# Longer attention-only lead-in, with retimed tile statistics, weight prefetch, ternary pacing and output tail

A Trainium2 kernel in raw Bass for eight cores, reviewed for correctness before it was run.

## The reference

~~~python
import numpy as np
import jax
import jax.numpy as jnp
def _softmax(x, axis=-1):
    return jax.nn.softmax(x, axis=axis)
def _gelu(x):
    return jax.nn.gelu(x, approximate=True)
def _silu(x):
    return jax.nn.silu(x)
def _sigmoid(x):
    return jax.nn.sigmoid(x)
def _layernorm(x, axis=-1, eps=1e-5):
    m = jnp.mean(x, axis=axis, keepdims=True)
    v = jnp.var(x, axis=axis, keepdims=True)
    return (x - m) / jnp.sqrt(v + eps)
def _scatter_add(tgt, idx, src, axis=0):
    return tgt.at[idx].add(src)
def _segment_sum(src, seg, n):
    return jax.ops.segment_sum(src, seg, n)
kernel_name = 'mk_prb_d1_jaxref_1024_69aaa1'
def setup_inputs(seed: int = 0):
    np.random.seed(seed)
    _w = jnp.asarray
    def _L0_attn_setup():
        import jax, jax.numpy as jnp
        import numpy as np
        B, T, E, H = (8, 2048, 1024, 1024)
        _LN_EPS = 0.001
        def _ln(x, g, b):
            mu = jnp.mean(x, axis=-1, keepdims=True)
            var = jnp.var(x, axis=-1, keepdims=True)
            return (x - mu) * jax.lax.rsqrt(var + _LN_EPS) * g + b
        def _time_shift(x):
            return jnp.pad(x[:, :-1], ((0, 0), (1, 0), (0, 0)))
        def _wkv(k, v, w, u):
            Bk, Tk, Hk = k.shape
            def step(carry, kv_t):
                aa, bb, pp = carry
                kt, vt = kv_t
                ww = u + kt
                q = jnp.maximum(pp, ww)
                e1 = jnp.exp(pp - q)
                e2 = jnp.exp(ww - q)
                out = (e1 * aa + e2 * vt) / (e1 * bb + e2)
                ww2 = pp + w
                q2 = jnp.maximum(ww2, kt)
                e1b = jnp.exp(ww2 - q2)
                e2b = jnp.exp(kt - q2)
                return ((e1b * aa + e2b * vt, e1b * bb + e2b, q2), out)
            init = (jnp.zeros((Bk, Hk), k.dtype), jnp.zeros((Bk, Hk), k.dtype), jnp.full((Bk, Hk), -1e+38, k.dtype))
            kT = jnp.swapaxes(k, 0, 1)
            vT = jnp.swapaxes(v, 0, 1)
            _, outs = jax.lax.scan(step, init, (kT, vT))
            return jnp.swapaxes(outs, 0, 1)
        key = jax.random.key(seed)
        ks = jax.random.split(key, 20)
        def glorot(k, shape):
            lim = np.sqrt(6.0 / (shape[0] + shape[1]))
            return jax.random.uniform(k, shape, jnp.float32, -lim, lim)
        return {'inputs': jax.random.normal(ks[0], (B, T, E), jnp.float32), 'ln1_g': jnp.ones((E,), jnp.float32), 'ln1_b': jnp.zeros((E,), jnp.float32), 'ln2_g': jnp.ones((E,), jnp.float32), 'ln2_b': jnp.zeros((E,), jnp.float32), 'tm_mix_k': jax.random.uniform(ks[1], (E,), jnp.float32, 0.0, 2.0 / E), 'tm_mix_v': jax.random.uniform(ks[2], (E,), jnp.float32, 0.0, 2.0 / E), 'tm_mix_r': jax.random.uniform(ks[3], (E,), jnp.float32, 0.0, (2.0 / E) ** 0.5), 'tm_Wk': glorot(ks[4], (E, H)), 'tm_Wv': glorot(ks[5], (E, H)), 'tm_Wr': glorot(ks[6], (E, H)), 'time_decay': jax.random.uniform(ks[7], (H,), jnp.float32, 0.0, 0.5), 'time_first': jax.random.uniform(ks[8], (H,), jnp.float32, 0.0, 0.05), 'Wo': glorot(ks[9], (H, E)), 'cm_mix_k': jax.random.uniform(ks[10], (E,), jnp.float32, 0.0, 2.0 / E), 'cm_mix_r': jax.random.uniform(ks[11], (E,), jnp.float32, 0.0, 2.0 / E), 'cm_Wk': glorot(ks[12], (E, 4 * H)), 'cm_Wv': glorot(ks[13], (4 * H, E)), 'cm_Wr': glorot(ks[14], (E, E))}
    _L0_attn_in = _L0_attn_setup()
    def _L0_ffn_setup():
        import jax, jax.numpy as jnp
        import numpy as np
        EMB = 1024
        FF = 4 * EMB
        def _ternary(w):
            scale = jnp.maximum(jnp.mean(jnp.abs(w)), 1e-08)
            w_t = jnp.clip(jnp.round(w / scale), -1.0, 1.0)
            return w + jax.lax.stop_gradient(w_t - w)
        key = jax.random.key(seed)
        kx, k1, k2, kb1, kb2 = jax.random.split(key, 5)
        x = jax.random.normal(kx, (4, 2048, EMB), dtype=jnp.float32)
        lim1 = 1.0 / np.sqrt(EMB)
        lim2 = 1.0 / np.sqrt(FF)
        W1 = jax.random.uniform(k1, (FF, EMB), jnp.float32, -lim1, lim1)
        b1 = jax.random.uniform(kb1, (FF,), jnp.float32, -lim1, lim1)
        W2 = jax.random.uniform(k2, (EMB, FF), jnp.float32, -lim2, lim2)
        b2 = jax.random.uniform(kb2, (EMB,), jnp.float32, -lim2, lim2)
        return {'x': x, 'W1': W1, 'b1': b1, 'W2': W2, 'b2': b2}
    _L0_ffn_in = _L0_ffn_setup()
    _d = {
        "L0_attn_inputs": _L0_attn_in["inputs"],
        "L0_attn_ln1_g": _L0_attn_in["ln1_g"],
        "L0_attn_ln1_b": _L0_attn_in["ln1_b"],
        "L0_attn_ln2_g": _L0_attn_in["ln2_g"],
        "L0_attn_ln2_b": _L0_attn_in["ln2_b"],
        "L0_attn_tm_mix_k": _L0_attn_in["tm_mix_k"],
        "L0_attn_tm_mix_v": _L0_attn_in["tm_mix_v"],
        "L0_attn_tm_mix_r": _L0_attn_in["tm_mix_r"],
        "L0_attn_tm_Wk": _L0_attn_in["tm_Wk"],
        "L0_attn_tm_Wv": _L0_attn_in["tm_Wv"],
        "L0_attn_tm_Wr": _L0_attn_in["tm_Wr"],
        "L0_attn_time_decay": _L0_attn_in["time_decay"],
        "L0_attn_time_first": _L0_attn_in["time_first"],
        "L0_attn_Wo": _L0_attn_in["Wo"],
        "L0_attn_cm_mix_k": _L0_attn_in["cm_mix_k"],
        "L0_attn_cm_mix_r": _L0_attn_in["cm_mix_r"],
        "L0_attn_cm_Wk": _L0_attn_in["cm_Wk"],
        "L0_attn_cm_Wv": _L0_attn_in["cm_Wv"],
        "L0_attn_cm_Wr": _L0_attn_in["cm_Wr"],
        "L0_ffn_W1": _L0_ffn_in["W1"],
        "L0_ffn_b1": _L0_ffn_in["b1"],
        "L0_ffn_W2": _L0_ffn_in["W2"],
        "L0_ffn_b2": _L0_ffn_in["b2"],
    }
    _x0 = _d["L0_attn_inputs"]
    _d["L0_attn_inputs"] = jax.random.normal(jax.random.fold_in(jax.random.key(seed), 1), (8, 8192, 1024), dtype=_x0.dtype)
    del _x0
    return _d
def reference(L0_attn_inputs, L0_attn_ln1_g, L0_attn_ln1_b, L0_attn_ln2_g, L0_attn_ln2_b, L0_attn_tm_mix_k, L0_attn_tm_mix_v, L0_attn_tm_mix_r, L0_attn_tm_Wk, L0_attn_tm_Wv, L0_attn_tm_Wr, L0_attn_time_decay, L0_attn_time_first, L0_attn_Wo, L0_attn_cm_mix_k, L0_attn_cm_mix_r, L0_attn_cm_Wk, L0_attn_cm_Wv, L0_attn_cm_Wr, L0_ffn_W1, L0_ffn_b1, L0_ffn_W2, L0_ffn_b2):
    def _L0_attn_ref(inputs, ln1_g, ln1_b, ln2_g, ln2_b, tm_mix_k, tm_mix_v, tm_mix_r, tm_Wk, tm_Wv, tm_Wr, time_decay, time_first, Wo, cm_mix_k, cm_mix_r, cm_Wk, cm_Wv, cm_Wr):
        import jax, jax.numpy as jnp
        import numpy as np
        B, T, E, H = (8, 2048, 1024, 1024)
        _LN_EPS = 0.001
        def _ln(x, g, b):
            mu = jnp.mean(x, axis=-1, keepdims=True)
            var = jnp.var(x, axis=-1, keepdims=True)
            return (x - mu) * jax.lax.rsqrt(var + _LN_EPS) * g + b
        def _time_shift(x):
            return jnp.pad(x[:, :-1], ((0, 0), (1, 0), (0, 0)))
        def _wkv(k, v, w, u):
            Bk, Tk, Hk = k.shape
            def step(carry, kv_t):
                aa, bb, pp = carry
                kt, vt = kv_t
                ww = u + kt
                q = jnp.maximum(pp, ww)
                e1 = jnp.exp(pp - q)
                e2 = jnp.exp(ww - q)
                out = (e1 * aa + e2 * vt) / (e1 * bb + e2)
                ww2 = pp + w
                q2 = jnp.maximum(ww2, kt)
                e1b = jnp.exp(ww2 - q2)
                e2b = jnp.exp(kt - q2)
                return ((e1b * aa + e2b * vt, e1b * bb + e2b, q2), out)
            init = (jnp.zeros((Bk, Hk), k.dtype), jnp.zeros((Bk, Hk), k.dtype), jnp.full((Bk, Hk), -1e+38, k.dtype))
            kT = jnp.swapaxes(k, 0, 1)
            vT = jnp.swapaxes(v, 0, 1)
            _, outs = jax.lax.scan(step, init, (kT, vT))
            return jnp.swapaxes(outs, 0, 1)
        x = inputs
        h = _ln(x, ln1_g, ln1_b)
        h1 = _time_shift(h)
        xk = h * tm_mix_k + h1 * (1.0 - tm_mix_k)
        xv = h * tm_mix_v + h1 * (1.0 - tm_mix_v)
        xr = h * tm_mix_r + h1 * (1.0 - tm_mix_r)
        k = xk @ tm_Wk
        v = xv @ tm_Wv
        r = xr @ tm_Wr
        wkv = _wkv(k, v, -jnp.exp(time_decay), time_first)
        x = x + jax.nn.sigmoid(r) * wkv @ Wo
        h = _ln(x, ln2_g, ln2_b)
        h1 = _time_shift(h)
        xk = h * cm_mix_k + h1 * (1.0 - cm_mix_k)
        xr = h * cm_mix_r + h1 * (1.0 - cm_mix_r)
        kc = jnp.square(jax.nn.relu(xk @ cm_Wk))
        rc = jax.nn.sigmoid(xr @ cm_Wr)
        x = x + rc * (kc @ cm_Wv)
        return x
    def _L0_ffn_ref(x, W1, b1, W2, b2):
        import jax, jax.numpy as jnp
        import numpy as np
        EMB = 1024
        FF = 4 * EMB
        def _ternary(w):
            scale = jnp.maximum(jnp.mean(jnp.abs(w)), 1e-08)
            w_t = jnp.clip(jnp.round(w / scale), -1.0, 1.0)
            return w + jax.lax.stop_gradient(w_t - w)
        h = jnp.einsum('bsd,fd->bsf', x, _ternary(W1)) + b1
        h = jax.nn.gelu(h, approximate=False)
        out = jnp.einsum('bsf,df->bsd', h, _ternary(W2)) + b2
        return out
    x = L0_attn_inputs
    xn = _layernorm(x, axis=-1)
    x = x + _L0_attn_ref(xn, L0_attn_ln1_g, L0_attn_ln1_b, L0_attn_ln2_g, L0_attn_ln2_b, L0_attn_tm_mix_k, L0_attn_tm_mix_v, L0_attn_tm_mix_r, L0_attn_tm_Wk, L0_attn_tm_Wv, L0_attn_tm_Wr, L0_attn_time_decay, L0_attn_time_first, L0_attn_Wo, L0_attn_cm_mix_k, L0_attn_cm_mix_r, L0_attn_cm_Wk, L0_attn_cm_Wv, L0_attn_cm_Wr) + _L0_ffn_ref(xn, L0_ffn_W1, L0_ffn_b1, L0_ffn_W2, L0_ffn_b2)
    return x
~~~

## The kernel before

This version passed the check below.

Parts that the change does not touch are left out, as marked.

~~~python
import itertools
import numpy as np
from collections import defaultdict
from contextlib import ExitStack
import concourse.bass as bass
import concourse.mybir as mybir
from concourse.bass_utils import run_bass_kernel_spmd
F32 = mybir.dt.float32
BF16 = mybir.dt.bfloat16
I8 = mybir.dt.int8
AF = mybir.ActivationFunctionType
ALU = mybir.AluOpType
AX = mybir.AxisListType.X
E = 1024
FF = 4096
EC = E // 128
FC = FF // 128
NT = 512
T_TOTAL = 8192
N_CORES = 8
LN0_EPS = 1e-5
LN_EPS = 1e-3
ENGS = ("tensor", "vector", "scalar", "sync", "gpsimd")
LAG = 4
NB_RING = 7
NB_EARLY = 4
BLOCK_NS = 1740.0
SUM_NS = 4200.0
WRITE1_NS = 5800.0
WRITE2_NS = 5400.0
LATE = 5
HOME = {("wkvr", g): ("six", g - 2) for g in range(2, 7)}
HOME[("wkvr", 7)] = ("xr2", 0)
HOME.update({("cwk", 2 * i): ("tin", i) for i in range(3)})
HOME.update({("cwv", 2 * (EC - LATE) + i): ("tin", i) for i in range(3)})
HOME.update({("cwk", 2 * i - 1): ("four", i) for i in range(1, 8)})
class Streams:
    OWN = {"tensor": "T", "vector": "V", "scalar": "S"}
    def __init__(self):
        self.ops = {k: [] for k in ENGS}
        self.count = defaultdict(int)
        self.seen = {k: defaultdict(int) for k in ENGS}
    def put(self, eng, fn, waits=(), sem="own", by=1):
        ws = []
        for tok in waits:
            if tok is None:
                continue
            s, v = tok
            if v > self.seen[eng][s]:
                self.seen[eng][s] = v
                ws.append((s, v))
        if sem == "own":
            sem = self.OWN.get(eng)
        if sem is not None:
            self.count[sem] += by
        self.ops[eng].append((ws, fn, sem, by))
        return (sem, self.count[sem]) if sem is not None else None
class Lanes:
    def __init__(self):
# ... lines 60 to 75 left out
    def pump(self):
        while self.budget > 0:
# ... lines 78 to 86 left out
            else:
                self.budget -= got
    def drain(self, lane, until=lambda: False):
        while lane in self.lanes and not until():
            ahead = next((x for x in self.lanes if x is not lane and x[0] < lane[0]), None)
# ... lines 92 to 110 left out
def build_program(t_total=T_TOTAL):
    n_tiles = t_total // NT
    nc = bass.Bass("TRN2", target_bir_lowering=False, dynamic_dma_scratch_size=4096)
    xS = nc.dram_tensor("xS", [n_tiles, 128, EC * NT], F32, kind="ExternalInput").ap()
    outS = nc.dram_tensor("outS", [n_tiles, 128, EC * NT], F32, kind="ExternalOutput").ap()
    xnS = nc.dram_tensor("xnS", [n_tiles, 128, EC * NT], BF16, kind="Internal").ap()
    resS = nc.dram_tensor("resS", [n_tiles, 128, EC * NT], F32, kind="Internal").ap()
    ROWS = {"wkvr": 8, "wo": 4, "cwr": 8, "cwk": 16, "cwv": 16, "w1t": 16, "w2t": 16}
    COLS = {"wkvr": 3072, "wo": 2048, "cwr": 1024, "cwk": 2048, "cwv": 2048,
            "w1t": 2048, "w2t": 2048}
    wdram, zdram = {}, {}
    for w in ROWS:
        wdram[w] = nc.dram_tensor(w, [ROWS[w] * 128, COLS[w]], F32, kind="ExternalInput").ap()
        zdram[w] = nc.dram_tensor("z" + w, [ROWS[w] * 128, COLS[w]], BF16, kind="Internal").ap()
    VEC = {"g1": EC, "b1v": EC, "g2": EC, "b2v": EC, "mk": EC, "mv": EC,
# ... lines 126 to 128 left out
    vdram = nc.dram_tensor("vecs", [128, n_vec], F32, kind="ExternalInput").ap()
    ctx = ExitStack()
    enter = ctx.enter_context
    def S(name, shape, dt=F32):
        return enter(nc.sbuf_tensor(name, shape, dt))
# ... lines 134 to 153 left out
    xn = [S(f"xn{i}", [128, EC * NT], BF16) for i in range(2)]
    xk = S("xk", [128, EC * NT], BF16)
    xv = S("xv", [128, EC * NT], BF16)
    xr = S("xr", [128, EC * NT], BF16)
    xk2 = S("xk2", [128, EC * NT], BF16)
    xr2 = S("xr2", [128, EC * NT], BF16)
# ... lines 160 to 162 left out
    SS = S("SS", [128, 2, NT])
    ND = S("ND", [128, 2, NT])
    ER = S("ER", [128, NT])
    GG = S("GG", [128, LATE * NT], BF16)
    TT = S("TT", [128, 3, 2 * NT])
    sq = TT.bitcast(BF16)
    hp = [S(f"hp{i}", [128, 2, NT + 1], BF16) for i in range(2)]
    MM = S("MM", [128, NT])
    R0 = S("R0", [128, NT])
    R01 = S("R01", [128, NT])
    R2 = S("R2", [128, NT])
    RC = [S(f"RC{i}", [128, NT]) for i in range(2)]
    RO = [S(f"RO{i}", [128, NT]) for i in range(3)]
    XC = [S(f"XC{i}", [128, NT]) for i in range(2)]
    ringA = [S(f"ra{i}", [128, 3072], BF16) for i in range(2)]
    ringB = [S(f"rb{i}", [128, 2048], BF16) for i in range(NB_RING)]
    ringC = [S(f"rc{i}", [128, 1024], BF16) for i in range(2)]
    tin = [ringB[NB_EARLY + i].bitcast(F32) for i in range(3)]
    tq = S("tq", [128, 1024], I8)
    tout = [t.bitcast(BF16) for t in XC]
    pb = [enter(nc.psum_tensor(f"pb{i}", [128, NT], F32)) for i in range(8)]
    semnames = (["T", "V", "S", "CONST", "X", "XP0", "XP1", "XP2", "XP3", "XNF"]
                + [f"A{i}" for i in range(2)] + [f"B{i}" for i in range(NB_RING)]
                + [f"C{i}" for i in range(2)]
                + [f"{u}{k}{i}" for u in "GW" for k, n in (("A", 2), ("B", NB_EARLY), ("C", 2)) for i in range(n)]
                + ["XN0", "XN1"] + [f"RL{i}" for i in range(3)] + [f"RS{i}" for i in range(3)]
                + ["XC0", "XC1", "TI0", "TI1", "TI2", "TO0", "TO1"]
                + [f"{u}X{w}{r}" for u in "GW" for w, r in HOME])
    sems = {nm: enter(nc.semaphore("sem_" + nm)) for nm in semnames}
    st = Streams()
    ln = Lanes()
    def DVE(fn, *waits):
        return st.put("vector", fn, waits)
    def ACT(fn, *waits):
        return st.put("scalar", fn, waits)
    def PE(fn, waits=(), inc=True):
        return st.put("tensor", fn, waits, sem="own" if inc else None)
    def dma(eng, sem, out, in_, *waits):
        return st.put(eng, lambda e: e.dma_start(out=out, in_=in_), waits, sem=sem, by=16)
    def ck(t, c):
        return t[:, c * NT:(c + 1) * NT]
    def pair(t, p):
# ... lines 205 to 207 left out
    tk = {}
    bank_free = [[] for _ in range(8)]
    tk["const"] = dma("scalar", "CONST", vecs[:], vdram)
    x_in = {0: [dma("sync", f"XP{p}", x[:, p * 1024:(p + 1) * 1024], xS[0][:, p * 1024:(p + 1) * 1024])
                for p in range(4)]}
    for t, val in [(mean_f, 1.0 / E), (hlast, 0.0), (h2last, 0.0), (carry, 0.0)] + \
            [(t, v) for v, t in cst.items()]:
        z = DVE(lambda v, t=t, val=val: v.memset(t[:], val))
    tk["init"] = DVE(lambda v: v.memset(carry[:, :, 0:1], -1.0e38), z)
    a = ACT(lambda s: s.activation(out=wdec[:], in_=cv["td"], func=AF.Exp), tk["const"], tk["init"])
    tk["wd0"] = DVE(lambda v: v.tensor_scalar_mul(out=wdec[:], in0=wdec[:], scalar1=-1.0), a)
    a = DVE(lambda v: v.tensor_add(cuw[:], wdec[:], cv["tf"]), tk["wd0"], tk["const"])
    tk["cuw"] = ACT(lambda s: s.activation(out=cuw[:], in_=cuw[:], func=AF.Exp), a)
    class Ring:
        def __init__(self, name, slots):
# ... lines 223 to 227 left out
    RING = {"wkvr": rA, "cwr": rC}
    zready = {}
    prepared = {}
    plan = {"A": [("wkvr", g) for g in range(2)],
            "B": [("wo", r) for r in range(4)] + [("cwk", r) for r in range(16) if ("cwk", r) not in HOME]
            + [("cwv", r) for r in range(2 * (EC - LATE))],
            "C": [("cwr", c) for c in [*range(EC - LATE, EC), *range(EC - LATE)]]}
    def prepare(ring):
        w, row = plan[ring.name].pop(0)
        i = ring.at % ring.n
        ring.at += 1
        ring.held += 1
        slot = ring.slots[i]
        rows = slice(row * 128, (row + 1) * 128)
        ready = dma("gpsimd", f"G{ring.name}{i}", slot[:], wdram[w][rows, :], *ring.free[i], *x_in[0])
        back = dma("sync", f"W{ring.name}{i}", zdram[w][rows, :], slot[:], ready)
        zready[(w, row)] = [back]
        prepared[(w, row)] = (slot, ready, ring, i, back)
    home_free = {}
    big_back = {}
    def prepare_home(w, row):
        kind, i = HOME[(w, row)]
        if kind == "tin":
            slot, users = ringB[NB_EARLY + i][:], [("tin", i)]
        elif kind == "xr2":
            slot, users = xr2[:, 0:3072], []
        elif kind == "six":
            slot, users = big[:, 3072 * i:3072 * (i + 1)], []
        else:
            slot = big[:, 2048 * i:2048 * (i + 1)]
            users = [("six", j) for j in range(5) if 3072 * j < 2048 * (i + 1) and 2048 * i < 3072 * (j + 1)]
        rows = slice(row * 128, (row + 1) * 128)
        ready = dma("gpsimd", f"GX{w}{row}", slot, wdram[w][rows, :], *x_in[0],
                    *[tok for u in users for tok in home_free.get(u, ())])
        back = dma("sync", f"WX{w}{row}", zdram[w][rows, :], slot, ready)
        zready[(w, row)] = [back]
        prepared[(w, row)] = (slot, ready, None, (kind, i), back)
        if kind == "four":
            big_back[i] = [back]
    def refill(*rings):
        for ring in rings:
            while plan[ring.name] and ring.held < ring.n:
                prepare(ring)
    ahead = {}
    def fetch(w, row):
        if (w, row) in prepared:
            return prepared.pop((w, row))
        if (w, row) in ahead:
            return ahead.pop((w, row))
        ring = RING.get(w, rB)
        assert ring.held < ring.n
        i = ring.at % ring.n
        ring.at += 1
        ring.held += 1
        slot = ring.slots[i]
        rows = slice(row * 128, (row + 1) * 128)
        sem = f"{ring.name}{i}"
        while len(zready.get((w, row), ())) < (2 if w in ("w1t", "w2t") else 1):
            ln.hurry()
        ready = dma("sync", sem, slot[:], zdram[w][rows, :], *ring.free[i], *zready[(w, row)])
        return slot, ready, ring, i, None
    def prefetch(w, row):
        ahead[(w, row)] = fetch(w, row)
    def release(unit, tok):
        ring, i, back = unit[2:]
        if ring is None:
            home_free[i] = [tok, back]
            return
        ring.free[i] = [tok, back]
        ring.held -= 1
        refill(ring)
    def block(bank, slot, col, rhs, start, stop, *waits):
        w = list(waits)
        if start:
            w += bank_free[bank]
        tok = None
        for k in range(8):
            tok = PE(lambda t, k=k: t.matmul(pb[bank][:], slot[:, col + k * 128:col + (k + 1) * 128],
                                             rhs[k], start=start and k == 0, stop=stop and k == 7),
                     w if k == 0 else (), inc=k == 7)
        return tok
    def rounds(jobs, parts):
        done = {}
        for at, (ks, ready) in enumerate(parts):
            for bank, slot, col, rhs, loaded in jobs:
                for k in ks:
                    w = [ready] if k == ks[0] else []
                    if at == 0 and k == ks[0]:
                        w += [loaded, *bank_free[bank]]
                    tok = PE(lambda t, bank=bank, slot=slot, col=col, rhs=rhs, k=k: t.matmul(
                        pb[bank][:], slot[:, col + k * 128:col + (k + 1) * 128], rhs[k], start=k == 0, stop=k == 7),
                        w, inc=k == 7)
                done[bank] = tok
# ... lines 321 to 327 left out
    big_free = [[] for _ in range(4)]
    def chunk_sums(total, parts, ready, *free):
        tok = DVE(lambda v: v.tensor_add(total, parts[0], parts[1]), ready, *free)
        yield 1220.0
        for part in parts[2:]:
            tok = DVE(lambda v, part=part: v.tensor_add(total, total, part), tok, ready)
            yield 1220.0
        tk["summed"] = DVE(lambda v: v.tensor_add(total[:, 0:NT], total[:, 0:NT], total[:, NT:2 * NT]), tok)
        yield 750.0
    def sum_partitions(total):
        bk = short_bank()
        tok = PE(lambda t: t.matmul(pb[bk][:], mean_f[:], total[:, 0:NT], start=True, stop=True),
                 [tk["summed"], *bank_free[bk]])
        ln.pos += 900.0
        return bk, tok
    def ln0_scales(j, bk2, t6):
        for r, key, scale, eps in ((R01, "rstd", 1.0 + LN_EPS, LN0_EPS * LN_EPS), (R0, "rstd0", 1.0, LN0_EPS)):
            a1 = ACT(lambda s_, r=r, scale=scale, eps=eps: s_.activation(
                out=r[:], in_=pb[bk2][:], func=AF.Ln, scale=scale, bias=eps),
                t6, tk.get("ln0_done"), tk.get("norm_done"))
            tk[f"{key}{j}"] = ACT(lambda s_, r=r: s_.activation(out=r[:], in_=r[:], func=AF.Exp, scale=-0.5), a1)
        bank_free[bk2] = [a1]
    def ln0_direct(j):
        if j < 2:
            bk = short_bank()
            for c in range(EC):
                t5 = PE(lambda t, c=c: t.matmul(pb[bk][:], mean_f[:], ck(x, c), start=c == 0, stop=c == EC - 1),
                        [tk["init"], x_in[j][c // 2], *(bank_free[bk] if c == 0 else ())], inc=c == EC - 1)
            ln.pos += 8000.0
        else:
            while tk.get("kvr_tile", -1) < j - 1:
                yield -1500.0
            total = xr.bitcast(F32)[:, 0:1024]
            yield from chunk_sums(total, [x[:, p * 1024:(p + 1) * 1024] for p in range(4)], x_in[j][0], tk["kvr_done"])
            yield -2500.0
            bk, t5 = sum_partitions(total)
        m0 = ACT(lambda s: s.activation(out=R0[:], in_=pb[bk][:], func=AF.Copy), t5, tk.get("norm_done"))
        bank_free[bk] = [m0]
        yield -2500.0
        d = []
        for p in range(4):
            d.append(DVE(lambda v, p=p: v.tensor_sub(pair(x, p), pair(x, p), twice(R0)), m0))
            yield 1220.0
        tk[f"centred{j}"] = d[-1]
        while j and tk.get("kvr_tile", -1) < j - 1:
            yield -1500.0
        for p in range(4):
            s = ACT(lambda s_, p=p: s_.activation(out=xk[:, p * 1024:(p + 1) * 1024], in_=x[:, p * 1024:(p + 1) * 1024],
                                                  func=AF.Square), d[p], tk.get("kvr_done"))
        yield -4500.0
        bk2 = short_bank()
        for c in range(EC):
            t6 = PE(lambda t, c=c: t.matmul(pb[bk2][:], mean_bf, ck(xk, c), start=c == 0, stop=c == EC - 1),
                    [s, *bank_free[bk2]] if c == 0 else (), inc=c == EC - 1)
        ln.pos += BLOCK_NS
        ln0_scales(j, bk2, t6)
    def ln0_stats(j):
        a0, b0 = TT[:, 0, :], TT[:, 1, :]
        t1 = DVE(lambda v: v.tensor_add(a0, x[:, 0:1024], x[:, 1024:2048]), *x_in[j][:2],
                 tk.get("sq_free"))
        yield 1220.0
        t2 = DVE(lambda v: v.tensor_add(b0, x[:, 2048:3072], x[:, 3072:4096]), *x_in[j][2:])
        yield 1220.0
        t3 = DVE(lambda v: v.tensor_add(a0, a0, b0), t1, t2)
        yield 1300.0
        t4 = DVE(lambda v: v.tensor_add(TT[:, 0, 0:NT], TT[:, 0, 0:NT], TT[:, 0, NT:2 * NT]), t3)
        yield 750.0
        yield -2500.0
        bk = short_bank()
        t5 = PE(lambda t: t.matmul(pb[bk][:], mean_f[:], TT[:, 0, 0:NT], start=True, stop=True),
                [t4, *bank_free[bk]])
        ln.pos += 900.0
        m0 = ACT(lambda s: s.activation(out=MM[:], in_=pb[bk][:], func=AF.Copy),
                 t5, tk.get("d_done"), tk.get("ln2_done"))
        bank_free[bk] = [m0]
        yield -2500.0
        d = []
# ... lines 405 to 409 left out
        for p in range(4):
            s = ACT(lambda s_, p=p: s_.activation(out=sq[:].rearrange("q a n -> q (a n)")[:, p * 1024:(p + 1) * 1024],
                                                  in_=x[:, p * 1024:(p + 1) * 1024], func=AF.Square), d[p], t5)
        yield -4500.0
        sqv = sq[:].rearrange("q a n -> q (a n)")
        yield from chunk_sums(TT[:, 2, :], [sqv[:, p * 1024:(p + 1) * 1024] for p in range(4)], s, tk.get("mixed"))
        yield -2500.0
        bk2, t6 = sum_partitions(TT[:, 2, :])
        tk["sq_free"] = t6
        ln0_scales(j, bk2, t6)
    hp_free = [None, None]
    tt_free = [None, None]
    hp_at = {"n": 0}
    def shift_mix(src_tok, p, gname, bname, last, src):
# ... lines 424 to 433 left out
        return h, i, a2
    def mix(h, i, ready, p, outs, first):
        tc = TT[:, 2, :].rearrange("q (c n) -> q c n", c=2)
        t = DVE(lambda v: v.tensor_sub(tc, h[:, :, 1:NT + 1], h[:, :, 0:NT]), ready,
# ... lines 438 to 491 left out
    def ln0_apply(j):
        yield from ln0_mix(j)
        yield from ln0_norm(j)
        load_x(j + 1)
    def ln2_apply(t, s1, s2, bk1, bk2):
        cur = xn[t % 2]
        a1 = ACT(lambda s: s.activation(out=MM[:], in_=pb[bk1][:], func=AF.Copy), s1,
# ... lines 499 to 509 left out
        for p in range(5):
            if p < 4:
# ... lines 512 to 516 left out
                nxt = (*shift_mix(t2, p, "g2", "b2v", h2last, ta), p)
                tt_free[p % 2] = nxt[2]
                yield 1300.0
            if pend is not None:
                for cost in mix(*pend, [("cmk", xk2), ("cmr", xr2)], free2):
                    yield cost
                tk[f"mix2_{pend[3]}"] = tk["mixed"]
            elif p == 0:
                yield -2000.0
            pend = nxt
        tk["ln2_done"] = t2
        tk["mix2"] = tk["mixed"]
        tk[f"ln2_{t}"] = tk["mix2"]
        mixer["hold"] = False
    wk = {}
    def wkv(t, g, kb, vb, rb, ktok, vtok, rtok, W4=W4, ER=ER, use=""):
        now, old = slice(1, NT + 1), slice(0, NT)
        w_b = wdec[:, g:g + 1].broadcast_to([128, NT])
        c0 = DVE(lambda v: v.tensor_copy(out=W4[:, 0:3, 0:1], in_=carry[:, g, 0:3].unsqueeze(2)),
                 wk.get("w4_free" + use), tk["init"], wk.get("carry_out"))
        p = DVE(lambda v: v.tensor_tensor_scan(out=W4[:, 0, now], data0=w_b, data1=pb[kb][:],
                                               initial=carry[:, g, 0:1], op0=ALU.add, op1=ALU.max),
                ktok, wk.get("carry_out"), tk["wd0"], wk.get("w4_free" + use))
        yield 1290.0
        d0 = DVE(lambda v: v.scalar_tensor_tensor(out=W4[:, 3, now], in0=W4[:, 0, old],
                                                  scalar=wdec[:, g:g + 1], in1=W4[:, 0, now],
                                                  op0=ALU.add, op1=ALU.subtract), p, c0)
        yield 800.0
        d1 = DVE(lambda v: v.tensor_sub(W4[:, 2, now], pb[kb][:], W4[:, 0, now]), p)
        bank_free[kb] = [d1]
        yield 700.0
        ex = ACT(lambda s: s.activation(out=W4[:, 2:4, now], in_=W4[:, 2:4, now], func=AF.Exp), d0, d1)
        er = ACT(lambda s: s.activation(out=ER[:], in_=pb[rb][:], func=AF.Exp, scale=-1.0), rtok, wk.get("er_free" + use))
        bank_free[rb] = [er]
        if wk.get("last") is not None:
            wk["last"]()
            yield 700.0
        yield -1500.0
        bv = DVE(lambda v: v.tensor_mul(W4[:, 1, now], W4[:, 2, now], pb[vb][:]), ex, vtok)
        bank_free[vb] = [bv]
        wk["banks"] = (t, g)
        yield 700.0
        s2 = DVE(lambda v: v.tensor_tensor_scan(out=SS[:, 1, :], data0=W4[:, 2, old], data1=W4[:, 3, now],
                                                initial=carry[:, g, 4:5], op0=ALU.add, op1=ALU.mult), ex, c0,
                 wk.get("carry_out"))
        yield 1290.0
        s1 = DVE(lambda v: v.tensor_tensor_scan(out=SS[:, 0, :], data0=W4[:, 1, old], data1=W4[:, 3, now],
                                                initial=carry[:, g, 3:4], op0=ALU.add, op1=ALU.mult), bv)
        yield 1350.0
        DVE(lambda v: v.tensor_copy(out=carry[:, g, 0:3].unsqueeze(2), in_=W4[:, 0:3, NT:NT + 1]), bv)
        if wk.get("last") is not None:
            wk["last"]()
        nd = DVE(lambda v: v.scalar_tensor_tensor(out=ND[:], in0=W4[:, 1:3, now], scalar=cuw[:, g:g + 1],
                                                  in1=SS[:], op0=ALU.mult, op1=ALU.add), s1, tk["cuw"], wk.get("nd_free"))
        wk["carry_out"] = DVE(lambda v: v.tensor_copy(out=carry[:, g, 3:5].unsqueeze(2), in_=SS[:, :, NT - 1:NT]), s1)
        wk["w4_free" + use] = wk["carry_out"]
        yield 1350.0
        de = DVE(lambda v: v.scalar_tensor_tensor(out=ND[:, 1, :], in0=ER[:], scalar=1.0, in1=ND[:, 1, :],
                                                  op0=ALU.add, op1=ALU.mult), nd, er)
        wk["er_free" + use] = de
        yield 800.0
        l1 = ACT(lambda s: s.activation(out=ND[:, 1, :], in_=ND[:, 1, :], func=AF.Ln), de)
        l2 = ACT(lambda s: s.activation(out=ND[:, 1, :], in_=ND[:, 1, :], func=AF.Exp, scale=-1.0), l1)
        def last():
            wk["nd_free"] = tk[f"att{g}"] = DVE(lambda v: v.tensor_mul(ck(att, g), ND[:, 0, :], ND[:, 1, :]), l2,
                                            tk.get("wo_done"))
            wk["last"] = None
# ... lines 584 to 589 left out
    def kvr_blocks(t, g, unit, banks):
        toks = []
        for i, (bk, src) in enumerate(zip(banks, (xk, xv, xr))):
            toks.append(block(bk, unit[0], i * 1024, [ck(src, k) for k in range(8)], True, True,
                              unit[1], tk[f"mix{t}"]))
            ln.advance(BLOCK_NS)
        release(unit, toks[-1])
        tk["kvr_done"] = toks[-1]
        if g == EC - 1:
            tk["kvr_tile"] = t
        return toks
    def first_recurrence(between):
        spare = TT[:].rearrange("q a n -> q (a n)")[:, 0:4 * (NT + 1)].rearrange("q (s n) -> q s n", s=4)
        wk["w4_free_odd"] = tk["mixed"]
        prev = None
        for g in range(EC):
            banks = (2, 3, 4) if g % 2 else (5, 6, 7)
            toks = kvr_blocks(0, g, fetch("wkvr", g), banks)
            run = wkv(0, g, *banks, *toks, *((spare, R2, "_odd") if g % 2 else ()))
            for cost in run:
                if cost == -1500.0:
                    break
            if prev is not None:
                for _ in prev:
                    pass
            prev = run
            between(g)
        for _ in prev:
            pass
        tt_free[:] = [wk["w4_free_odd"]] * 2
        tk["mixed"] = wk["w4_free_odd"]
    def kvr_group(t, g):
        unit = fetch("wkvr", g)
        prev = wkv_lanes[-1] if wkv_lanes else None
        if prev is not None:
            ln.drain(prev, lambda: wk.get("banks") == wk["begun"])
        toks = kvr_blocks(t, g, unit, (5, 6, 7))
        if t == 1 and g + 2 < EC:
            prefetch("wkvr", g + 2)
        def run():
            for cost in wkv(t, g, 5, 6, 7, *toks):
                yield cost
        if prev is not None and prev in ln.lanes:
            ln.drain(prev)
        wk["begun"] = (t, g)
        wkv_lanes.append(ln.start(1, run()))
    ro_free = [None] * 3
    ro_at = {"n": 0}
    xc_free = [None, None]
    xc_at = {"n": 0}
    q_free = [None]
    staged = []
    to_load = [(w, n) for w in ("w1t", "w2t", "w1t", "w2t") for n in range(32)]
    def tern_load():
        if to_load:
            w, n = to_load.pop(0)
            i = (127 - len(to_load)) % 3
            row, half = n // 2, n % 2
            staged.append((i, dma("gpsimd", f"TI{i}", tin[i][:], wdram[w][row * 128:(row + 1) * 128,
                                                                         half * 1024:(half + 1) * 1024],
                                  *home_free[("tin", i)])))
    def tern_sum(base):
        for n in range(32):
            i, tok = staged.pop(0)
            o = n % 2
            xc_free[o] = tk["acc"] = ACT(
                lambda s, i=i, o=o, n=n: s.activation(out=tout[o][:], in_=tin[i][:], func=AF.Abs,
                                                      accum_out=acc[:, base + n:base + n + 1]),
                tok, xc_free[o])
            home_free[("tin", i)] = [xc_free[o]]
            tern_load()
            yield 1
# ... lines 662 to 710 left out
    def w1_stage(f):
        short["banks"], short["at"] = [2, 3, 4, 5, 6, 7], 0
        unit = None
        for m in range(FC):
            if m % 2 == 0:
                unit = fetch("w1t", m // 2)
            bk = short_bank()
            tok = block(bk, unit[0], (m % 2) * 1024, [ck(xk2, k) for k in range(8)], True, True,
                        unit[1], tk[f"xnf{f}"])
            if m % 2:
                release(unit, tok)
            gel[m] = ACT(lambda s, m=m, bk=bk: s.activation(out=ck(big, m), in_=pb[bk][:], func=AF.Gelu,
                                                            bias=cv["b1f"][:, m:m + 1]), tok, *big_free[m // 8])
            bank_free[bk] = [gel[m]]
            ln.advance(BLOCK_NS)
        tk["w1_done"] = tok
    def res_load(f, c):
# ... lines 728 to 730 left out
        xc_at["n"] += 1
        a = dma("gpsimd", f"RL{r}", RO[r][:], resS[f][:, c * NT:(c + 1) * NT], ro_free[r], res_tok[(f, c)])
        b = dma("gpsimd", f"XC{q}", XC[q][:], xS[f][:, c * NT:(c + 1) * NT], xc_free[q])
        return r, a, q, b
    def w2_stage(f):
        held = [res_load(f, 0), res_load(f, 1)]
        unit = None
        for c in range(EC):
            bk = c % 2
            for q in range(4):
                if q % 2 == 0:
                    unit = fetch("w2t", 2 * c + q // 2)
                tok = block(bk, unit[0], (q % 2) * 1024, [ck(big, 8 * q + k) for k in range(8)], q == 0, q == 3,
                            unit[1], gel[8 * q + 7])
                if q % 2:
                    release(unit, tok)
                if c == EC - 1:
                    big_free[q] = [tok]
                if q < 3:
                    ln.advance(BLOCK_NS)
            r, a, xq, bx = held.pop(0)
            e1 = DVE(lambda v, r=r, c=c, bk=bk: v.scalar_tensor_tensor(
                out=RO[r][:], in0=pb[bk][:], scalar=cv["b2f"][:, c:c + 1], in1=RO[r][:],
                op0=ALU.add, op1=ALU.add), tok, a)
            bank_free[bk] = [e1]
            e2 = DVE(lambda v, r=r, xq=xq: v.tensor_add(RO[r][:], RO[r][:], XC[xq][:]), e1, bx)
            xc_free[xq] = e2
            ro_free[r] = dma("gpsimd", f"RS{r}", outS[f][:, c * NT:(c + 1) * NT], RO[r][:], e2)
            if c + 2 < EC:
                held.append(res_load(f, c + 2))
            ln.advance(BLOCK_NS, 1550.0)
    def wo_stage(t, split=False):
        short["banks"], short["at"] = [2, 3, 4, 5, 6, 7], 0
        cur = xn[t % 2]
        rhs = [ck(att, k) for k in range(8)]
        units, early = {}, {}
        if split:
            for r in range(3):
                units[r] = fetch("wo", r)
            early = rounds([(2 + c, units[c // 2][0], (c % 2) * 1024, rhs, units[c // 2][1]) for c in range(6)],
                           [(range(7), tk["att6"]), ((7,), tk["att7"])])
        for c in range(EC):
            if c % 2 == 0 and c // 2 not in units:
                units[c // 2] = fetch("wo", c // 2)
            unit = units[c // 2]
            bk = 2 + c if 2 + c in early else short_bank()
            if bk in early:
                tok = early.pop(bk)
            else:
                tok = block(bk, unit[0], (c % 2) * 1024, rhs, True, True, unit[1], tk["att7"])
            if c % 2:
                release(unit, tok)
            ev = DVE(lambda v, c=c, bk=bk: v.tensor_add(ck(cur, c), ck(cur, c), pb[bk][:]), tok, xn_st[t])
            bank_free[bk] = [ev]
            if c % 2:
                p = c // 2
                s = ACT(lambda s_, p=p: s_.activation(
                    out=xk2[:, p * 1024:(p + 1) * 1024], in_=cur[:, p * 1024:(p + 1) * 1024], func=AF.Square),
                    ev, tk.get("w1_done"), tk.get("cwk_done"))
            if not early:
                n = 6 if split and c == 5 else 1
                ln.advance(n * BLOCK_NS, n * 750.0)
        tk["wo_done"] = tok
# ... lines 794 to 932 left out
    def finish_lanes():
        for lane in list(ln.lanes):
            ln.drain(lane)
    refill(rA)
    for g in range(2, EC):
        prepare_home("wkvr", g)
    refill(rB)
    for row in (0, 2, 4):
        prepare_home("cwk", row)
    ln.drain(ln.start(2, ln0_direct(0)))
    ln.drain(ln.start(2, ln0_mix(0)))
    lane_n = ln.start(2, ln0_norm(0))
    def beside(g):
        if g == 0:
            ln.drain(lane_n)
        if g == 2:
            load_x(1)
        for row in {3: (1, 3), 4: (5,), 5: (7, 9), 6: (11, 13)}.get(g, ()):
            prepare_home("cwk", row)
    big_back[0] = [prepared[("wkvr", 2)][4]]
    first_recurrence(beside)
    lane_s = ln.start(1.5, ln0_direct(1))
    ln.drain(lane_s, lambda: "centred1" in tk)
    refill(rC)
    prefetch("wkvr", 0)
    prefetch("wkvr", 1)
    for t in range(LAG):
        tk["attention_alone"] = t
        for lane in [x for x in ln.lanes if x is not lane_s]:
            ln.drain(lane)
        if t == 1:
            for r in range(4):
                prefetch("wo", r)
            plan["B"] = [("cwv", r) for r in range(2 * (EC - LATE), 16) if ("cwv", r) not in HOME]
        ev, s = wo_stage(t, True)
        lane2 = ln2_stats(t, ev, s)
        lane_m = ln.start(2, itertools.chain(after_ln2(t), ln0_mix(t + 1)))
        if t:
            value_part(t - 1, range(EC - LATE, EC), gates)
        lane_n = ln.start(3, ln0_norm(t + 1))
        ln.drain(lane2)
        if t == 1:
            ln.pace(tern_run(), SUM_NS)
        first, every = (20, 3) if t < LAG - 1 else (20, 5)
        def mixed(t=t, lane=lane_m):
            ln.drain(lane)
            if t == 0:
                for i in range(3):
                    prepare_home("cwv", 2 * (EC - LATE) + i)
        def normed(t=t, lane=lane_n):
            ln.drain(lane)
            load_x(t + 2)
        def stats(t=t):
            nonlocal lane_s
            lane_s = ln.start(1.5, ln0_direct(t + 2))
        hooks = {first: mixed, first + 3: normed, first + 14: stats}
        gates = channel_stage(t, range(EC if t == LAG - 1 else EC - LATE), first, every, hooks, t == 0)
    finish_lanes()
    for t in range(LAG, n_tiles):
        f = t - LAG
        if f == 1:
            ln.pace_out()
            rB.n = NB_RING
            for i in range(3):
                rB.free[NB_EARLY + i] = home_free[("tin", i)]
        apply0 = ln.start(2, ln0_apply(t + 1)) if t + 1 < n_tiles else None
        w1_stage(f)
        ev, s = wo_stage(t)
        if apply0 is not None:
            ln.drain(apply0)
        lane2 = ln.start(0, ln2_hidden(t, ev, s))
        w2_stage(f)
        ln.drain(lane2)
        def stats_next(t=t):
            if t + 2 < n_tiles:
                ln.start(3, ln0_stats(t + 2))
        channel_stage(t, range(EC), 0, 9, {24: stats_next})
        finish_lanes()
    for f in range(max(n_tiles - LAG, 0), n_tiles):
        w1_stage(f)
        if f + 1 < n_tiles:
            load_xnf(f + 1)
        w2_stage(f)
    st.put("gpsimd", lambda g: g.engine_nop(),
           [(f"RS{r}", st.count[f"RS{r}"]) for r in range(3)], sem=None)
    with nc.Block() as blk:
        def realize(name):
            def body(eng):
                for ws, fn, sem, by in st.ops[name]:
                    for s, v in ws:
                        eng.wait_ge(sems[s], v)
                    ins = fn(eng)
                    if sem is not None:
                        ins.then_inc(sems[sem], by)
            return body
        blk.tensor(realize("tensor"))
        blk.vector(realize("vector"))
        blk.scalar(realize("scalar"))
        blk.sync(realize("sync"))
        blk.gpsimd(realize("gpsimd"))
    ctx.close()
    return nc
# ... lines 1035 to 1046 left out
def _x_stream(x2d, t_total=T_TOTAL):
    n_tiles = t_total // NT
    a = x2d.T.reshape(EC, 128, n_tiles, NT)
    return np.ascontiguousarray(a.transpose(2, 1, 0, 3).reshape(n_tiles, 128, EC * NT))
def _x_unstream(s, t_total=T_TOTAL):
    n_tiles = t_total // NT
    a = s.reshape(n_tiles, 128, EC, NT).transpose(2, 1, 0, 3)
    return np.ascontiguousarray(a.reshape(E, t_total).T)
# ... lines 1055 to 1079 left out
):
    x = np.asarray(L0_attn_inputs, dtype=np.float32)
    B, T, E_ = x.shape
# ... lines 1083 to 1111 left out
~~~

## The change

The change lengthens the attention-only lead from four tiles to five and slows the paced ternary weight conversion to fill the extra time. The first layernorm's statistics in `ln0_direct` for tiles 2 and later move their scratch from `xr`/`xk` into `TT`, so they need not wait for the previous tile's key/value/receptance matmuls. Tile 1's weight prefetches move to the scalar DMA queue inside the recurrence. The output stage adds the residual before the matmul result is ready, and the last store goes out on the sync queue.

~~~diff
--- before.py
+++ after.py
@@ -20,15 +20,15 @@
 N_CORES = 8
 LN0_EPS = 1e-5
 LN_EPS = 1e-3
 ENGS = ("tensor", "vector", "scalar", "sync", "gpsimd")
-LAG = 4
+LAG = 5
 NB_RING = 7
 NB_EARLY = 4
 BLOCK_NS = 1740.0
-SUM_NS = 4200.0
-WRITE1_NS = 5800.0
-WRITE2_NS = 5400.0
+SUM_NS = 5800.0
+WRITE1_NS = 8000.0
+WRITE2_NS = 6000.0
 LATE = 5
 HOME = {("wkvr", g): ("six", g - 2) for g in range(2, 7)}
 HOME[("wkvr", 7)] = ("xr2", 0)
 HOME.update({("cwk", 2 * i): ("tin", i) for i in range(3)})
@@ -180,9 +180,9 @@
     tin = [ringB[NB_EARLY + i].bitcast(F32) for i in range(3)]
     tq = S("tq", [128, 1024], I8)
     tout = [t.bitcast(BF16) for t in XC]
     pb = [enter(nc.psum_tensor(f"pb{i}", [128, NT], F32)) for i in range(8)]
-    semnames = (["T", "V", "S", "CONST", "X", "XP0", "XP1", "XP2", "XP3", "XNF"]
+    semnames = (["T", "V", "S", "CONST", "X", "LAST", "XP0", "XP1", "XP2", "XP3", "XNF"]
                 + [f"A{i}" for i in range(2)] + [f"B{i}" for i in range(NB_RING)]
                 + [f"C{i}" for i in range(2)]
                 + [f"{u}{k}{i}" for u in "GW" for k, n in (("A", 2), ("B", NB_EARLY), ("C", 2)) for i in range(n)]
                 + ["XN0", "XN1"] + [f"RL{i}" for i in range(3)] + [f"RS{i}" for i in range(3)]
@@ -268,9 +268,9 @@
         for ring in rings:
             while plan[ring.name] and ring.held < ring.n:
                 prepare(ring)
     ahead = {}
-    def fetch(w, row):
+    def fetch(w, row, queue="sync"):
         if (w, row) in prepared:
             return prepared.pop((w, row))
         if (w, row) in ahead:
             return ahead.pop((w, row))
@@ -283,12 +283,12 @@
         rows = slice(row * 128, (row + 1) * 128)
         sem = f"{ring.name}{i}"
         while len(zready.get((w, row), ())) < (2 if w in ("w1t", "w2t") else 1):
             ln.hurry()
-        ready = dma("sync", sem, slot[:], zdram[w][rows, :], *ring.free[i], *zready[(w, row)])
+        ready = dma(queue, sem, slot[:], zdram[w][rows, :], *ring.free[i], *zready[(w, row)])
         return slot, ready, ring, i, None
-    def prefetch(w, row):
-        ahead[(w, row)] = fetch(w, row)
+    def prefetch(w, row, queue="sync"):
+        ahead[(w, row)] = fetch(w, row, queue)
     def release(unit, tok):
         ring, i, back = unit[2:]
         if ring is None:
             home_free[i] = [tok, back]
@@ -354,12 +354,11 @@
                 t5 = PE(lambda t, c=c: t.matmul(pb[bk][:], mean_f[:], ck(x, c), start=c == 0, stop=c == EC - 1),
                         [tk["init"], x_in[j][c // 2], *(bank_free[bk] if c == 0 else ())], inc=c == EC - 1)
             ln.pos += 8000.0
         else:
-            while tk.get("kvr_tile", -1) < j - 1:
-                yield -1500.0
-            total = xr.bitcast(F32)[:, 0:1024]
-            yield from chunk_sums(total, [x[:, p * 1024:(p + 1) * 1024] for p in range(4)], x_in[j][0], tk["kvr_done"])
+            total = TT[:, 0, :]
+            yield from chunk_sums(total, [x[:, p * 1024:(p + 1) * 1024] for p in range(4)], x_in[j][0], *tt_free,
+                                  tk.get("mixed"), tk.get("sq_free"))
             yield -2500.0
             bk, t5 = sum_partitions(total)
         m0 = ACT(lambda s: s.activation(out=R0[:], in_=pb[bk][:], func=AF.Copy), t5, tk.get("norm_done"))
         bank_free[bk] = [m0]
@@ -368,19 +367,23 @@
         for p in range(4):
             d.append(DVE(lambda v, p=p: v.tensor_sub(pair(x, p), pair(x, p), twice(R0)), m0))
             yield 1220.0
         tk[f"centred{j}"] = d[-1]
-        while j and tk.get("kvr_tile", -1) < j - 1:
+        while j == 1 and tk.get("kvr_tile") is None:
             yield -1500.0
+        squares = xk if j < 2 else sq[:].rearrange("q a n -> q (a n)")
         for p in range(4):
-            s = ACT(lambda s_, p=p: s_.activation(out=xk[:, p * 1024:(p + 1) * 1024], in_=x[:, p * 1024:(p + 1) * 1024],
-                                                  func=AF.Square), d[p], tk.get("kvr_done"))
+            s = ACT(lambda s_, p=p: s_.activation(out=squares[:, p * 1024:(p + 1) * 1024],
+                                                  in_=x[:, p * 1024:(p + 1) * 1024], func=AF.Square),
+                    d[p], t5, tk.get("kvr_done") if j < 2 else None)
         yield -4500.0
         bk2 = short_bank()
         for c in range(EC):
-            t6 = PE(lambda t, c=c: t.matmul(pb[bk2][:], mean_bf, ck(xk, c), start=c == 0, stop=c == EC - 1),
+            t6 = PE(lambda t, c=c: t.matmul(pb[bk2][:], mean_bf, ck(squares, c), start=c == 0, stop=c == EC - 1),
                     [s, *bank_free[bk2]] if c == 0 else (), inc=c == EC - 1)
         ln.pos += BLOCK_NS
+        if j >= 2:
+            tk["sq_free"] = t6
         ln0_scales(j, bk2, t6)
     def ln0_stats(j):
         a0, b0 = TT[:, 0, :], TT[:, 1, :]
         t1 = DVE(lambda v: v.tensor_add(a0, x[:, 0:1024], x[:, 1024:2048]), *x_in[j][:2],
@@ -547,8 +550,10 @@
         yield 700.0
         ex = ACT(lambda s: s.activation(out=W4[:, 2:4, now], in_=W4[:, 2:4, now], func=AF.Exp), d0, d1)
         er = ACT(lambda s: s.activation(out=ER[:], in_=pb[rb][:], func=AF.Exp, scale=-1.0), rtok, wk.get("er_free" + use))
         bank_free[rb] = [er]
+        if t == 1 and g + 2 < EC:
+            prefetch("wkvr", g + 2, "scalar")
         if wk.get("last") is not None:
             wk["last"]()
             yield 700.0
         yield -1500.0
@@ -623,10 +628,8 @@
         prev = wkv_lanes[-1] if wkv_lanes else None
         if prev is not None:
             ln.drain(prev, lambda: wk.get("banks") == wk["begun"])
         toks = kvr_blocks(t, g, unit, (5, 6, 7))
-        if t == 1 and g + 2 < EC:
-            prefetch("wkvr", g + 2)
         def run():
             for cost in wkv(t, g, 5, 6, 7, *toks):
                 yield cost
         if prev is not None and prev in ln.lanes:
@@ -748,15 +751,18 @@
                     big_free[q] = [tok]
                 if q < 3:
                     ln.advance(BLOCK_NS)
             r, a, xq, bx = held.pop(0)
-            e1 = DVE(lambda v, r=r, c=c, bk=bk: v.scalar_tensor_tensor(
+            e1 = DVE(lambda v, r=r, xq=xq: v.tensor_add(RO[r][:], RO[r][:], XC[xq][:]), a, bx)
+            xc_free[xq] = e1
+            e2 = DVE(lambda v, r=r, c=c, bk=bk: v.scalar_tensor_tensor(
                 out=RO[r][:], in0=pb[bk][:], scalar=cv["b2f"][:, c:c + 1], in1=RO[r][:],
-                op0=ALU.add, op1=ALU.add), tok, a)
-            bank_free[bk] = [e1]
-            e2 = DVE(lambda v, r=r, xq=xq: v.tensor_add(RO[r][:], RO[r][:], XC[xq][:]), e1, bx)
-            xc_free[xq] = e2
-            ro_free[r] = dma("gpsimd", f"RS{r}", outS[f][:, c * NT:(c + 1) * NT], RO[r][:], e2)
+                op0=ALU.add, op1=ALU.add), tok, e1)
+            bank_free[bk] = [e2]
+            if f == n_tiles - 1 and c == EC - 1:
+                dma("sync", "LAST", outS[f][:, c * NT:(c + 1) * NT], RO[r][:], e2)
+            else:
+                ro_free[r] = dma("gpsimd", f"RS{r}", outS[f][:, c * NT:(c + 1) * NT], RO[r][:], e2)
             if c + 2 < EC:
                 held.append(res_load(f, c + 2))
             ln.advance(BLOCK_NS, 1550.0)
     def wo_stage(t, split=False):
@@ -964,8 +970,10 @@
             for r in range(4):
                 prefetch("wo", r)
             plan["B"] = [("cwv", r) for r in range(2 * (EC - LATE), 16) if ("cwv", r) not in HOME]
         ev, s = wo_stage(t, True)
+        if t:
+            ln.drain(lane_s)
         lane2 = ln2_stats(t, ev, s)
         lane_m = ln.start(2, itertools.chain(after_ln2(t), ln0_mix(t + 1)))
         if t:
             value_part(t - 1, range(EC - LATE, EC), gates)
@@ -1013,9 +1021,9 @@
         if f + 1 < n_tiles:
             load_xnf(f + 1)
         w2_stage(f)
     st.put("gpsimd", lambda g: g.engine_nop(),
-           [(f"RS{r}", st.count[f"RS{r}"]) for r in range(3)], sem=None)
+           [(f"RS{r}", st.count[f"RS{r}"]) for r in range(3)] + [("LAST", st.count["LAST"])], sem=None)
     with nc.Block() as blk:
         def realize(name):
             def body(eng):
                 for ws, fn, sem, by in st.ops[name]:
~~~

## The check

The check is the build for the chip, then a run in the instruction-level simulator with its race detector on. The run must end, and the outputs must be finite and agree with the reference within bounds. The ways it can end:

A. it passes
B. a data race: two accesses to the same memory (SBUF, PSUM or DRAM) that nothing orders, a PSUM bank conflict among them
C. a semaphore race: a wait that different increments can meet, or an increment or clear that is not ordered with a wait and can change what the wait sees
D. deadlock or hang: instructions wait on each other for ever, whether the build finds the cycle, the simulator stops, or the run times out
E. NaN or inf turns up in an output or on the way
F. wrong values: finite, but they differ from the reference by more than the check allows
G. a read of memory that was never written or still holds another tile's data, or an access out of bounds
H. the build refuses the kernel: no space, an operand or instruction that the hardware rules do not allow, or a check of the builder such as low-precision accumulation
I. the chip stops the program with an error

## The review, before the run

**`TT` as scratch in `ln0_direct`, j >= 2.** The first `chunk_sums` add into `TT[:, 0, :]` waits on `*tt_free`, `tk.get("mixed")` and `tk.get("sq_free")`. These are the last ACT reader, the last mix and the last PE reader of the scratch. `squares` covers 4096 bf16, which is exactly `TT[:, 0:2, :]`, so it overwrites `total`. The ACT squares now wait on `t5`, the matmul that read `total`. `TT[:, 2, :]` is untouched.

**Next writer of `TT`.** This is `ln2_apply(t)`, while PE may still be reading `squares` for `t6`. The new `if t: ln.drain(lane_s)` puts `t6` into the PE stream before `ln2_stats`. `ln2_apply` opens with an ACT wait on `s1`, a later count of the same `T` semaphore. DVE work that depends on that ACT result is therefore after `t6`. The first `TT` write in `ln2_apply` is not shown, but it should need the mean. At t=0 the lane is j=1, which uses `xk`, not `TT`.

**Other `TT` users in the channel stage.** The steady phase already runs `ln0_stats` in `TT` beside `channel_stage`, and `ln0_apply` beside `w1_stage` and `wo_stage`. Those stages must therefore leave `TT` alone. The hooks at 20 and 23 drain `ln0_mix(t+1)` and `ln0_norm(t+1)` before the hook at 34 starts `ln0_direct(t+2)`. This also covers `x`, `R0` and `R01`, which keep their `norm_done`/`ln0_done` waits.

**PSUM banks.** `sum_partitions` and the ACT copy are emitted with no yield between them, and so are `t6` and `ln0_scales`. `bank_free` is current when another stage asks for a bank. Starting earlier overlaps the kvr banks 5 to 7, as the steady `ln0_stats` at hook 24 already does.

**`wkvr` prefetch on the scalar queue.** The ring has two slots. After `release` of group g, held is 1 (g+1); the prefetch of g+2 makes 2, so the assert holds. `kvr_group(g+1)` drains the earlier lane until `wk["banks"]` matches, and that is set after the prefetch. Row g+2 is therefore in `ahead` before its fetch. The slot's free token is the same PE token that `er` waited on.

**Semaphores `A0`/`A1`, now raised by two queues.** Each new DMA waits on a PE token whose matmuls waited on the previous increment. At most one increment of 16 is outstanding per semaphore. This is safe unless a tool rule forbids sharing across queues.

**`w2_stage`.** `e1` waits on `a` and `bx`, and `xc_free` becomes `e1`, its only reader. `e2` waits on `tok` and `e1`, and `bank_free` becomes `e2`. The last store uses `LAST` once, and the final nop waits for it. `RO[r]` is not loaded again after that.

**LAG = 5.** Tiles 5 to 15 run steadily and f runs 0 to 15. `ln0_direct` reaches j=6, where `ln0_apply(6)` picks it up. No engine waits on a token emitted later, so no cycle is visible. About 91 semaphores are in use.

**Least trusted: ternary pacing against `XC`.** `tout` aliases `XC`, and `res_load` does not record its load in `xc_free`. If conversion steps that write `tout` remained while `w2_stage(0)` holds both `XC` buffers, they could race with the loads.
- Old need: 64·4200 + 32·5800 + 32·5400 = 627 µs.
- New need: 64·5800 + 32·8000 + 32·6000 = 819 µs, which is 192 µs more.
- The added tile gives 104 blocks·1740 = 181 µs, plus the layernorm position increments.

The balance is within a step or so of the version that passed. The code that would settle it (`tern_write`, `Lanes.pace`) is not shown.

**Numerics.** The squares are still bf16 and the sums fp32. The output additions are only reassociated.

Chances: A 75%, B 9%, C 4%, D 3%, E 1%, F 2%, G 2%, H 3%, I 1%.

Forecast: A

## The result

The version passed the check. It also gave the right result on a Trainium2 chip.

## Which parts matter

Each of these was run through the same check:

- the change without its part at lines 372 to 383 (from `while j and tk.get("kvr_tile", -1) < j - 1:`) of the kernel before: passed the check
- the change without its part at lines 752 to 1017 (from `e1 = DVE(lambda v, r=r, c=c, bk=bk: v.scalar_tensor_tensor(`) of the kernel before: failed with a data race ("RaceCondition: Single-core race (core 0) / WRITE(TT) without proper synchronization with prior op WRITE(TT) which is Activation instruction #840, but this WRITE is only synchronized with Activation instructions through #833. / Prior Instruction I-32844 : ACT Activation out=[dt.bfloat16@TT_set+2048:[[6144, 128], [1, 1024]]] in=[dt.float32@x_set+2048:[[4096, 128], [1, 1024]], 0, 1, 0] func=ActivationFunctionType.Square  update:S[sem_S]++1")

## Why

The riskiest place is `TT`, which `ln0_direct` now uses as scratch for j >= 2. Inside the generator the order comes from tokens.
- The first sum into `total = TT[:, 0, :]` waits on `*tt_free`, `tk.get("mixed")` and `tk.get("sq_free")`.
- `squares` covers 4 × 1024 bf16, which is `TT[:, 0:2, :]`, so it overwrites `total`. The Square activations therefore also wait on `t5`, the matmul that read `total`.

Within the lead-in loop, what follows in `TT` belongs to the next second layernorm. There, as far as the printed code shows, the order comes from emission order, through the new lines `if t:` and `ln.drain(lane_s)` before `lane2 = ln2_stats(t, ev, s)`.
- The drain finishes the lane, so `t6`, which waits on the last square, stands in the PE stream before the second layernorm's matmuls.
- `ln2_apply` begins with an ACT copy waiting on `s1`, which by its place is a later value of the same `T` semaphore.
- Work that depends on that copy is then behind the squares and behind their reader.

The run without the part at lines 752 to 1017 decides this. It failed with an unordered "WRITE(TT)" against a Square into `TT`. The reported steps of 6144 and 4096 are row lengths in elements, so the offset 2048 is also in elements. The instruction is then p=2 of the four squares.

The four are emitted without a yield between them. If the tool numbers activations consecutively, they are #838 to #841. The late write was ordered only through #833, so it waited for none of them.

Of what that part holds, only the drain bears on `TT`. The `w2_stage` changes concern `RO`, `XC` and output banks, and the last hunk is the final wait. The drain alone was not removed in a run of its own, and the message does not name the late writer.

The run without the part at lines 372 to 383 passed. There the squares go to `xk` behind `kvr_done`, as before. Moving the squares to `TT` is therefore not needed for correctness; its natural gain is dropping the wait for the previous tile's matmuls. For j = 1 the new condition `tk.get("kvr_tile") is None` means the same as the old one. Dropping only the wait on `t5`, or only `tk["sq_free"] = t6`, was not run.

The `wkvr` prefetch has two ring slots and stays within them. `release` of group g leaves one held, and the prefetch of g+2 makes two. It stands after `er`, an ACT instruction that already waited on `rtok`, the token that frees the slot. The `A0` and `A1` semaphores now rise from two queues. A slot's next load waits for matmuls that waited for its last load, so one increment of 16 is outstanding at most. A prefetch before `release` would trip `assert ring.held < ring.n` (not run).

In `w2_stage`, `e1` waits on both loads `a` and `bx` and frees `XC`. `e2` waits on `tok` and `e1` and frees the bank. The store waits on `e2`. The final nop waits on `LAST` as well as the `RS` counts, so the last store is covered. Leaving `bank_free` at `e1` would have let PE overwrite a bank before `e2` read it (not run).

The evidence does not settle how much room the slower ternary pacing leaves before `w2_stage(0)` takes `XC`. It shows that these constants pass with `LAG = 5`; no other values were run with it.

## On a chip

The chip run also gave the right result, so no wrong value from a missing order showed in it; how often it was run is not shown. For the two-queue semaphores this rests on the code and on the Trainium skill's DMA page, which says that two transfers in flight on one semaphore can satisfy a wait early. The code keeps at most one in flight on each of `A0` and `A1`.

## The review in hindsight

The forecast was right. The deciding step was "The new `if t: ln.drain(lane_s)` puts `t6` into the PE stream before `ln2_stats`", followed by the chain from `s1` through ACT to the next `TT` writer. The run without that part failed on a `TT` write against these squares, which supports the argument.

The review leaned on the first `TT` write in `ln2_apply` needing the mean and said that this was not shown; the pass agrees with it.

The weighting leaves one remark. "Least trusted" went to ternary pacing, while the only failing run, one without the drain, points at `TT`. The review gave the emission order that the drain sets up, but did not say that without the drain the later `TT` write could be unordered. The pacing doubt was reasonable but stayed open: the added time was set against the added blocks without reaching a margin.

## What to carry to other kernels

When scratch moves into a buffer that another stage also writes, list the next writer as well as the previous readers. If the next writer does not wait on the new user's token, find which other wait covers that token because of the order of emission, since emission order by itself does not hold one engine behind another, and treat a drain or join placed there as a synchronization line: the run without the part holding the drain raced on exactly that buffer. When one semaphore is raised from two DMA queues, count the transfers that can be in flight on it at once and keep it to one.
